# A change to a kernel

A Trainium2 kernel in raw Bass. Each change is traced through the code before it is run; then its result is given, and at the end why.

## The inputs

From the reference program:

~~~python
kernel_name = 'mk_adaln_ffn_d1_seqx_r4_36aad2'
~~~

The reference program's inputs, by name, type and shape:

~~~text
x: float32 [32, 64, 512]
itok_B_1_198: int32 [32]
L0_cond_weights: float32 [200, 64, 64]
L0_ffn_gate_W_packed: int32 [4096, 256]
L0_ffn_gate_scales: float32 [4096, 16]
L0_ffn_up_W_packed: int32 [4096, 256]
L0_ffn_up_scales: float32 [4096, 16]
L0_ffn_down_W_packed: int32 [512, 2048]
L0_ffn_down_scales: float32 [512, 128]
~~~

## The kernel

This version passes the check below. Parts that the changes do not touch are left out, as marked.

~~~python
from contextlib import ExitStack
import concourse.bass as bass
from concourse import mybir
F32 = mybir.dt.float32
F16 = mybir.dt.float16
I32 = mybir.dt.int32
U16 = mybir.dt.uint16
U32 = mybir.dt.uint32
ALU = mybir.AluOpType
ACT = mybir.ActivationFunctionType
AX = mybir.AxisListType
P = 128
G = 4
R = 32
N = 512
LO_UP = 2.0 ** 11
H_EXP = 12
W_EXP = 10
# ... lines 19 to 24 stand in the diff
GATE, UP, DOWN = range(3)
A11, A12, A22, S1, S2, S3, S4 = range(7)
FIRST21, FIRST22 = A22, S1
B11, B21, B22, T4, T1, T2, T3, B12 = range(8)
FACTORS = {1: (A11, B11), 2: (A12, B21), 3: (S4, B22), 4: (A22, T4), 5: (S1, T1), 6: (S2, T2), 7: (S3, T3)}
X, V, Z = range(3)
BANK_OF = {1: V, 6: V, 7: V, 4: V, 2: X, 5: Z, 3: Z}
OPENS = (1, 2, 5)
C22, C11, C21, C12 = range(4)
# ... lines 34 to 43 stand in the diff
FIRST_PRODUCT = {key: n for n, key in enumerate(k for k in FIRST_ORDER if type(k) is tuple)}
SUM = {key: n for n, key in enumerate((q, kind) for q in (C11, C22, C12) for kind in (GATE, UP))}
COPY = {key: n for n, key in enumerate((p, kind) for p in (1, 6, 7) for kind in (GATE, UP))}
KEPT_AT = {1: 0, 6: 1, 7: 2}
QUAD_AT = {C11: 0, C12: 1, C22: 2}
QUAD = {key: n for n, key in enumerate((C11, C22, C21, C12))}
# ... lines 50 to 56 stand in the diff
    SAMPLES, _, D = cond_w.shape
    MLP = gate_q.shape[0]
    TOK = B * D
    TT = TOK // P
    KC = H // P
# ... lines 62 to 64 left out
    SCALES = MLP * H // R // P
# ... lines 66 to 68 left out
    with ctx:
        def sb(name, shape, dt):
            return ctx.enter_context(nc.sbuf_tensor(name, shape, dt))
        def sem(name):
            return ctx.enter_context(nc.semaphore(name))
        acc = sb("acc", [P, TT, H], F32)
        hidden = sb("hidden", [P, 2, OPERANDS, 2, 2, N], F16)
# ... lines 76 to 82 left out
        shifted = sb("shifted", [P, 2, N], I32)
        codes = sb("codes", [P, 2, N], U16)
        w_row = sb("w_row", [P, 2, N], F32)
        w_col = sb("w_col", [P, 4, N], F32)
        w_sum = sb("w_sum", [P, 4, 2, P], F32)
# ... lines 88 to 104 stand in the diff
        inter_unit = sb("inter_unit", [P, 2], F32)
# ... lines 106 to 112 stand in the diff
        held = sb("held", [P, B], I32)
        chan = sb("chan", [P, TT], I32)
        row = sb("row", [P, TT], U32)
        bank = ctx.enter_context(nc.psum_tensor("bank", [P, 8, N], F32))
        all_scales = hidden[:, 1].rearrange("p o s k t -> p (o s k t)")[:, 0:2 * 3 * (SCALES + 1)].bitcast(
            F32).rearrange("p (k s) -> p k s", k=3)
        mix = split[:, 0, 1].rearrange("p q t -> p (q t)").bitcast(F32).rearrange("p (t d) -> p t d", d=D)
# ... lines 120 to 132 stand in the diff
        who_first_loaded = sem("who_first_loaded")
        who_first_held = sem("who_first_held")
        who_loaded = sem("who_loaded")
# ... lines 136 to 164 stand in the diff
        h_lo_done = [sem(f"h_lo_done{j}") for j in range(2)]
        mix_gathered = [sem(f"mix_gathered{k}") for k in range(TT)]
        mix_loaded = [sem(f"mix_loaded{k}") for k in range(4)]
# ... lines 168 to 209 left out
        def raw_of(j, which):
            s, t = {B11: (0, 0), B12: (0, 1), B21: (1, 0), B22: (1, 1)}[which]
            return raw[j][:, 2 * s:2 * s + 2, t * N:(t + 1) * N]
# ... lines 213 to 216 left out
        def operand_half(j, lo, which):
            if which == B12:
                return spare[(2 if j else 0) if not lo else (0 if j else 1)]
            return hidden[:, j, which, lo]
        def load_x(engine, k):
            tiles = slice(k * 2, k * 2 + 2)
            engine.dma_start(acc[:, tiles, :], x_tok[tiles].rearrange("t p h -> p t h")).then_inc(x_loaded[k], 16)
        def load_packed(engine, i, kind):
            words, scale = ((gate_q, gate_s), (up_q, up_s), (down_q, down_s))[kind]
            run = 2 if kind == DOWN else KC
            for g in range(G):
                to = slice(g * R, (g + 1) * R)
                if kind == DOWN:
                    w_from = words[:, i * (2 * G * HP) + g * 2 * HP:i * (2 * G * HP) + (g + 1) * 2 * HP]
                    s_from = scale[:, i * (2 * G) + g * 2:i * (2 * G) + (g + 1) * 2]
                else:
                    w_from = words[i * 2 * P:(i + 1) * 2 * P, g * KC * HP:(g + 1) * KC * HP]
                    s_from = scale[i * 2 * P:(i + 1) * 2 * P, g * KC:(g + 1) * KC]
                engine.dma_start(packed[to, kind, :].rearrange("r (b w) -> r b w", w=run * HP),
                                 w_from.rearrange("(b r) w -> r b w", r=R)).then_inc(packed_loaded[kind], 16)
                engine.dma_start(scales[to, kind, :].rearrange("r (b k) -> r b k", k=run),
                                 s_from.rearrange("(b r) k -> r b k", r=R)).then_inc(packed_loaded[kind], 16)
        def load_mix(sequencer, engine, b):
            tile, side = b // 2, b % 2
# ... lines 241 to 247 stand in the diff
            sp.dma_start(who_first[:, :], itok.rearrange("(o b) -> o b", o=1)).then_inc(who_first_loaded, 16)
            def load(i, kind):
                if i:
# ... lines 251 to 267 stand in the diff
                    load(i, kind)
            for t in range(TT):
                sp.wait_ge(acc_done, TILES * (UNITS - 2) + t + 1)
                sp.dma_start(out_tok[t], acc[:, t, :]).then_inc(stored, 16)
            sp.wait_ge(stored, 16 * TT)
        @block.gpsimd
        def _(pool):
# ... lines 275 to 285 left out
            def scale(i, kind, c):
# ... lines 287 to 295 left out
            def sums(i, kind):
                a1, a2 = (col(i, kind, c).rearrange("p (a k r) -> p k a r", k=KC, r=R) for c in range(2))
                s = [w_sum[:, n].rearrange("p k (a r) -> p k a r", r=R) for n in range(4)]
                done = 4 * (2 * (i - 1) + kind)
# ... lines 300 to 309 left out
            def weights_lo(i, kind):
# ... lines 311 to 326 left out
                nc.gpsimd.tensor_tensor(lo[:, S1:S4 + 1], w_sum[:, :], hi[:, S1:S4 + 1],
                                        ALU.subtract).then_inc(w_lo_done, 1)
                nc.gpsimd.tensor_tensor(
                    lo[:, A22].rearrange("p k (a r) -> p k a r", r=R), a2[:, 2:4],
                    hi[:, A22].rearrange("p k (a r) -> p k a r", r=R), ALU.subtract).then_inc(w_lo_done, 1)
            def down_lo(i, c):
                pool.wait_ge(w_hi_done, half(i, DOWN, c + 1))
                nc.gpsimd.tensor_tensor(
# ... lines 335 to 337 left out
                    ALU.subtract).then_inc(w_lo_done, 1)
            def hidden_lo(j, which):
                pool.wait_ge(h_hi_done[j], operand(which))
                if j and which == B12:
                    pool.wait_ge(product_done, products_before(1))
# ... lines 343 to 349 stand in the diff
            for u in range(UNITS):
                i = u // 2 + 1
                if u == 0:
                    scale(0, DOWN, 0)
                    scale(0, DOWN, 1)
# ... lines 355 to 394 left out
        @block.scalar
        def _(act):
            act.dma_start(who[:, :], itok.rearrange("(o b) -> o b", o=1).to_broadcast([P, B])
# ... lines 398 to 422 stand in the diff
                    act.wait_ge(w_sum_done, 4 * (2 * (i - 1) + kind) + 4)
                    nc.scalar.activation(hi[:, S1:S4 + 1], w_sum[:, :], ACT.Copy).then_inc(w_hi_done, 1)
                    return
                act.wait_ge(w_col_done, piece(i, kind, stage - 1) + 1)
                if i >= 2:
                    act.wait_ge(product_done, products_before(2 * (i - 1)))
                a = col(i, kind, stage - 1).rearrange("p (a k r) -> p k a r", k=KC, r=R)
                if stage == 1 or i == 0:
                    first_block = A11 if stage == 1 else FIRST21
                    nc.scalar.activation(hi[:, first_block:first_block + 2].rearrange("p o k (a r) -> p (o k) a r", r=R), a,
                                         ACT.Copy).then_inc(w_hi_done, 1)
                else:
                    nc.scalar.activation(hi[:, A22].rearrange("p k (a r) -> p k a r", r=R), a[:, 2:4],
                                         ACT.Copy).then_inc(w_hi_done, 1)
            def down_hi(i, c):
                act.wait_ge(w_col_done, piece(i, DOWN, c) + 1)
                if i >= 2:
                    act.wait_ge(tile_done, TILES * 2 * (i - 1))
                to = (slice(None), i % 2, 0, slice(None), slice(c * 256, (c + 1) * 256))
# ... lines 442 to 445 left out
                nc.scalar.activation(w_down[:, i % 2, 2, :, c * 256:(c + 1) * 256], w_down[to], ACT.Copy,
                                     scale=1.0 / LO_UP).then_inc(w_small_done, 1)
            def keep_product(u, n, kind):
# ... lines 449 to 453 left out
                if n == 7:
                    act.wait_ge(inter_lo_done if kind == GATE else inter_done, quad(u - 1, C22))
                nc.scalar.activation(part[:, kind, KEPT_AT[n], :], product_bank(kind, n), ACT.Copy).then_inc(kept_done, 1)
            def gelu(u, q):
                unit = gate_unit[:, u % 2:u % 2 + 1]
                if u < 2 or q == C21:
                    act.wait_ge(product_done, product(u, GATE, 4 if u >= 2 else q))
                    if u:
                        act.wait_ge(inter_lo_done, quad(u - 1, q))
                    to = first[:, :] if q == C21 else part[:, GATE, QUAD_AT[q], :]
                    nc.scalar.activation(to, quad_bank(GATE, q), ACT.Gelu_apprx_tanh, scale=unit).then_inc(gelu_done, 1)
                    return
                act.wait_ge(sum_done, summed(u, q, GATE))
                nc.scalar.activation(part[:, GATE, QUAD_AT[q], :], part[:, GATE, QUAD_AT[q], :], ACT.Gelu_apprx_tanh,
                                     scale=unit).then_inc(gelu_done, 1)
            def inter_hi(u, q):
                act.wait_ge(inter_done, quad(u, q))
                if u >= 2:
                    act.wait_ge(tile_done, TILES * (u - 1))
                source = first[:, :] if q == C21 else part[:, GATE, QUAD_AT[q], :]
# ... lines 474 to 523 stand in the diff
            weights_hi(1, GATE, 2)
            gelu(0, C22)
            hidden_hi(0, T1)
            hidden_hi(0, T2)
            inter_hi(0, C12)
            hidden_hi(0, T3)
            hidden_hi(0, T4)
# ... lines 531 to 538 stand in the diff
            weights_hi(1, UP, 1)
            inter_hi(1, C21)
            weights_hi(1, UP, 2)
            gelu(1, C12)
            weights_hi(1, UP, 3)
# ... lines 544 to 591 left out
        def _(dve):
            dve.wait_ge(who_first_loaded, 16)
            nc.vector.tensor_scalar(held_first[:, :], who_first[:, :], 0.0, float(SAMPLES - 1), ALU.max,
                                    ALU.min).then_inc(who_first_held, 1)
# ... lines 596 to 599 left out
            dve.wait_ge(chan_made, 2)
            for b in range(2):
                side = slice(b * C, (b + 1) * C)
# ... lines 603 to 609 stand in the diff
            def shift(i, kind, t):
                dve.wait_ge(packed_loaded[kind], (i + 1) * (16 * LOADS))
                if i or kind:
                    dve.wait_ge(codes_done, 3 * i + kind)
                source = packed[:, kind, :]
                if kind != DOWN:
                    source = source.rearrange("p (a c w) -> p c a w", a=G, c=2)
                    to = shifted[:, t, :].rearrange("p (c a w) -> p c a w", a=G, c=2)
                else:
                    to = shifted[:, t, :]
# ... lines 620 to 628 left out
            def scale_units(i, kind):
                source = scales[:, kind, :]
                if kind != DOWN:
                    source = source.rearrange("p (a c k) -> p c a k", a=G, c=2)
                    to = scale_now[:, kind, :].rearrange("p (c a k) -> p c a k", a=G, c=2)
                else:
                    to = scale_now[:, kind, :]
                nc.vector.tensor_scalar(to, source, w_factor[:, kind:kind + 1], None, ALU.mult).then_inc(scale_done, 1)
            def scale(i, kind, c):
                dve.wait_ge(codes_done, 3 * i + kind + 1)
                dve.wait_ge(scale_done, 3 * i + kind + 1)
                nc.vector.tensor_tensor(
# ... lines 641 to 643 left out
                    ALU.mult).then_inc(w_row_done, 1)
            def turn(i, kind, c):
# ... lines 646 to 651 left out
                elif i:
                    dve.wait_ge(w_lo_done, half(i - 1, UP, last_stage(i - 1)))
                if kind == DOWN:
                    source, to = w_row[:, c, :], w_col[:, n % 4, :]
                else:
# ... lines 657 to 684 stand in the diff
                nc.vector.tensor_scalar(h_square[:, one], h_top[:, one], h_top[:, one],
                                        2.0 ** -(INTER_EXP + DOWN_EXP), ALU.mult, ALU.mult).then_inc(h_square_done, 1)
                dve.wait_ge(h_factor_done, j + 1)
                nc.vector.scalar_tensor_tensor(
                    inter_unit[:, one], h_factor[:, one],
                    LO_UP * 2.0 ** (INTER_EXP - 2 * (H_EXP + W_EXP) - CODE_EXP), w_factor[:, 0:1], ALU.mult, ALU.mult)
                dve.wait_ge(h_square_done, j + 1)
                nc.vector.tensor_tensor(down_unit[:, one], h_square[:, one], w_product[:, :],
                                        ALU.mult).then_inc(units_ready, 1)
            def differences(j, both):
# ... lines 695 to 701 stand in the diff
                    nc.vector.tensor_tensor(t2, b22, t1, ALU.subtract).then_inc(t_done[j], 1)
# ... lines 703 to 715 stand in the diff
                dve.wait_ge(kept_done, copied(u, copy, kind))
                whole = part[:, kind, QUAD_AT[q], :]
                nc.vector.tensor_tensor(whole, product_bank(kind, n), whole, ALU.add).then_inc(sum_done, 1)
            def inter(u, q):
                dve.wait_ge(gelu_done, quad(u, q))
                unit = inter_unit[:, u % 2:u % 2 + 1]
                gate = first[:, :] if q == C21 else part[:, GATE, QUAD_AT[q], :]
                if u < 2 or q == C21:
                    dve.wait_ge(product_done, product(u, UP, 4 if u >= 2 else q))
                    up = quad_bank(UP, q)
                else:
                    dve.wait_ge(sum_done, summed(u, q, UP))
                    up = part[:, UP, QUAD_AT[q], :]
                nc.vector.scalar_tensor_tensor(gate, gate, unit, up, ALU.mult, ALU.mult).then_inc(inter_done, 1)
            def inter_lo(u, q):
                dve.wait_ge(inter_hi_done, quad(u, q))
                source = first[:, :] if q == C21 else part[:, GATE, QUAD_AT[q], :]
                nc.vector.scalar_tensor_tensor(split[:, 1, u % 2, q, :], split[:, 0, u % 2, q, :], -LO_UP, source,
                                               ALU.mult, ALU.add).then_inc(inter_lo_done, 1)
            def add_down(u, k):
                dve.wait_ge(tile_done, TILES * u + k + 1)
# ... lines 737 to 801 stand in the diff
            hidden_lo(1, B21)
            inter_lo(0, C21)
            turn(1, GATE, 0)
            turn(1, GATE, 1)
# ... lines 806 to 841 left out
            for u in range(2, UNITS):
# ... lines 843 to 895 left out
                if more and not even:
                    turn(i, DOWN, 1)
                add_down(u - 1, 7)
                inter_lo(u, C12)
            for k in range(TILES):
# ... lines 901 to 924 stand in the diff
            def thrice(ps, terms, opens):
                for n, (a_hi, a_lo, b_hi, b_lo, b_hi_for_lo) in enumerate(terms):
                    nc.tensor.matmul(ps, a_hi, b_hi, start=(opens and n == 0), stop=False, skip_group_check=True)
                    nc.tensor.matmul(ps, a_hi, b_lo, start=False, stop=False, skip_group_check=True)
                    made = nc.tensor.matmul(ps, a_lo, b_hi_for_lo, start=False, stop=(n == len(terms) - 1),
                                            skip_group_check=True)
                return made
            def multiply(u, kind, n):
                i, j = u // 2, u % 2
                a, b = FACTORS[n]
                if n == 1:
                    pe.wait_ge(gelu_done if kind == GATE else inter_done, quad(u - 1, C21))
                elif n in (2, 5) and u == 2:
                    pe.wait_ge(gelu_done if kind == GATE else inter_done, quad(1, C22 if n == 2 else C12))
                elif n in (2, 5):
                    pe.wait_ge(sum_done, summed(u - 1, C11 if n == 2 else C12, kind))
                elif n in (6, 7, 4):
                    pe.wait_ge(kept_done, copied(u, {6: 1, 7: 6, 4: 7}[n], kind))
                else:
                    pe.wait_ge(sum_done, summed(u, C22, kind))
# ... lines 945 to 948 left out
                thrice(product_bank(kind, n),
                       [(w_hi[:, i % 2, kind, a, kc], w_lo[:, i % 2, kind, a, kc],
                         hidden[:, j, b, 0, kc], hidden[:, j, b, 1, kc], hidden[:, j, b, 0, kc])
# ... lines 952 to 958 stand in the diff
                if j == 0:
                    pe.wait_ge(w_lo_done, half(0, kind, 1 if q in (C11, C12) else 2))
                for a, b in TERMS[q]:
                    if b in (B11, B21):
                        pe.wait_ge(h_early_lo_done[j], 1 if b == B11 else 2)
                    else:
                        pe.wait_ge(h_lo_done[j], LATE[b] + 1)
                thrice(quad_bank(kind, q),
                       [(w_hi[:, 0, kind, a, kc], w_lo[:, 0, kind, a, kc], operand_half(j, 0, b)[:, kc],
                         operand_half(j, 1, b)[:, kc], operand_half(j, 0, b)[:, kc])
                        for a, b in TERMS[q] for kc in range(2)], True).then_inc(product_done, 1)
            def down(u, k):
# ... lines 971 to 974 left out
                quads = (C11, C21) if k < 4 else (C12, C22)
                if k % 4 == 0:
# ... lines 977 to 983 stand in the diff
                thrice(down_bank(k),
                       [(split[:, 0, u % 2, q, tokens], split[:, 1, u % 2, q, tokens],
# ... lines 986 to 1027 stand in the diff
                else:
                    down(0, what)
            for u in range(2, UNITS):
                for what in UNIT_ORDER:
# ... lines 1032 to 1048 left out
        args.append(nc.dram_tensor(name, a.shape, mybir.dt.from_np(a.dtype), kind="ExternalInput").ap())
# ... lines 1050 to 1052 left out
~~~

## The check

Each version is built for the chip and then run in the instruction-level simulator with its race detector on. The run must end, and the outputs must be finite and agree with the reference within bounds. A version can fail by a data race, a semaphore race, a deadlock, NaN or inf, wrong values, a read of memory that it has not written, or a refusal by the build. The simulator fills memory that was never written with NaN and refuses most reads of bytes that still belong to an earlier tile.

## Change 1, to the kernel above

~~~diff
--- before.py
+++ after.py
@@ -19,6 +19,7 @@
 DOWN_EXP = 12
 INTER_EXP = -13
 LEAST = 2.0 ** -60
+LEAST_FACTOR = 2.0 ** -40
 EXP_BITS = 0x7F800000
 CODE_MASK = 0x8E00
 CODE_EXP = 14
@@ -34,10 +35,11 @@
 QUAD_BANK = {C11: X, C21: V, C12: Z, C22: X}
 TERMS = {C11: ((A11, B11), (A12, B21)), C21: ((FIRST21, B11), (FIRST22, B21)),
          C12: ((A11, B12), (A12, B22)), C22: ((FIRST21, B12), (FIRST22, B22))}
+BOUND = 2.0 * 64.0
 UNIT_ORDER = ((GATE, 1), (UP, 1), 0, (GATE, 2), (UP, 2), 1, (GATE, 6), (UP, 6), 2, (GATE, 7), (UP, 7), 3,
               (GATE, 5), (UP, 5), 4, (GATE, 4), (UP, 4), 5, (GATE, 3), (UP, 3), 6, 7)
-FIRST_ORDER = ((GATE, C11), "last tiles", (GATE, C21), "turn", (UP, C11), "spread", (UP, C21), (GATE, C12),
-               (GATE, C22), (UP, C12), (UP, C22))
+FIRST_ORDER = ("tiles 0", (GATE, C11), (GATE, C21), "tiles 1", "tiles 2", "turn", (UP, C11), "spread", (UP, C21),
+               "tiles 3", (GATE, C12), (GATE, C22), (UP, C12), (UP, C22))
 SECOND_ORDER = (0, 1, (GATE, C11), (GATE, C21), 2, (UP, C11), 3, (UP, C21), 4, (GATE, C12), 5, (GATE, C22), 6,
                 (UP, C12), 7, (UP, C22))
 PRODUCT = {key: n for n, key in enumerate(k for k in UNIT_ORDER if type(k) is tuple)}
@@ -50,7 +52,7 @@
 FIRST_QUAD = {key: n for n, key in enumerate((C11, C21, C12, C22))}
 SPLIT = {key: n for n, key in enumerate((B11, B21, B12, B22, T1, T2, T3, T4))}
 LATE = {key: n for n, key in enumerate((B12, B22, T1, T2, T3, T4))}
-H_ORDER = (4, 5, 0, 1, 6, 7, 2, 3)
+H_BANKS = (((0, 1), (2, 3), (4, 5), (6, 7)), ((2, 3), (6, 7), (2, 5), (6, 7)))
 DIRECT, PRODUCTS, SUMS, QUADS, TILES, OPERANDS = 8, 14, 6, 4, 8, 7
 def build(nc, x, itok, cond_w, gate_q, gate_s, up_q, up_s, down_q, down_s, out):
     B, C, H = x.shape
@@ -88,17 +90,16 @@
         part = sb("part", [P, 2, 3, N], F32)
         first = sb("first", [P, N], F32)
         h_full = sb("h_full", [P, KC, 2 * N], F32)
-        w_max = sb("w_max", [P, 3], F32)
-        w_top = sb("w_top", [P, 3], F32)
+        most = sb("most", [P, 7], F32)
+        top = sb("top", [P, 7], F32)
         w_factor = sb("w_factor", [P, 3], F32)
-        h_max = sb("h_max", [P, 2, TILES // 2 + 1], F32)
-        h_most = sb("h_most", [P, 2], F32)
+        x_max = sb("x_max", [P, 2, TILES // 2 + 1], F32)
+        mix_max = sb("mix_max", [P, 2, 2], F32)
         behind = sb("behind", [P, P], I32)
         identity = sb("identity", [P, P], F32)
-        ones = sb("ones", [3, P], F32)
-        w_largest = sb("w_largest", [3, 1], F32)
-        w_diagonal = sb("w_diagonal", [3, 3], F32)
-        h_largest = sb("h_largest", [1, 2], F32)
+        ones = sb("ones", [5, P], F32)
+        largest = sb("largest", [5, 2], F32)
+        diagonal = sb("diagonal", [5, 2, 5], F32)
         h_top = sb("h_top", [P, 2], F32)
         h_factor = sb("h_factor", [P, 2], F32)
         gate_unit = sb("gate_unit", [P, 2], F32)
@@ -106,7 +107,7 @@
         down_unit = sb("down_unit", [P, 2], F32)
         h_square = sb("h_square", [P, 2], F32)
         w_product = sb("w_product", [P, 1], F32)
-        warm = sb("warm", [3, P], F32)
+        warm = sb("warm", [5, P], F32)
         who_first = sb("who_first", [1, B], I32)
         held_first = sb("held_first", [1, B], I32)
         who = sb("who", [P, B], I32)
@@ -120,13 +121,14 @@
         raw = [h_full, hidden[:, 1, T4:].rearrange("p o s k t -> p (o s k t)").bitcast(F32).rearrange(
             "p (k t) -> p k t", k=KC)]
         spare = [part[:, UP, n, :].bitcast(F16).rearrange("p (k t) -> p k t", k=2) for n in range(3)]
-        rows_ps, all_ps = bank[:, 7, 0:P], bank[:, 7, P:P + 3]
+        rows_ps, all_ps = bank[:, 7, 0:P], bank[:, 7, P:P + 5]
+        w_top = top[:, 0:3]
         def product_bank(kind, n):
             return bank[:, kind * 3 + BANK_OF[n], :]
         def quad_bank(kind, q):
             return bank[:, kind * 3 + QUAD_BANK[q], :]
-        def half_bank(n, b):
-            return bank[:, 2 * n + b, :].rearrange("p (k i d) -> p k i d", k=KC, i=2)
+        def half_bank(j, n, b):
+            return bank[:, H_BANKS[j][n][b], :].rearrange("p (k i d) -> p k i d", k=KC, i=2)
         def down_bank(k):
             return bank[:, 6 + k % 2, :]
         x_loaded = [sem(f"x_loaded{k}") for k in range(TT // 2)]
@@ -136,29 +138,27 @@
         chan_made = sem("chan_made")
         who_held = sem("who_held")
         row_made = sem("row_made")
-        scales_loaded = sem("scales_loaded")
+        scales_loaded = [sem(f"scales_loaded{k}") for k in range(3)]
         least_set = sem("least_set")
         w_max_done = sem("w_max_done")
+        x_max_done = sem("x_max_done")
+        mix_max_done = sem("mix_max_done")
+        bound_done = sem("bound_done")
         behind_made = sem("behind_made")
         identity_made = sem("identity_made")
-        w_max_turned = sem("w_max_turned")
-        w_largest_done = sem("w_largest_done")
-        w_diagonal_done = sem("w_diagonal_done")
-        w_top_done = sem("w_top_done")
-        w_power_done = sem("w_power_done")
+        most_turned = sem("most_turned")
+        largest_done = sem("largest_done")
+        diagonal_done = sem("diagonal_done")
+        top_spread = sem("top_spread")
+        power_done = sem("power_done")
         w_factor_done = sem("w_factor_done")
         h_ready = sem("h_ready")
         h_full_done = sem("h_full_done")
-        h_max_done = sem("h_max_done")
-        h_most_done = sem("h_most_done")
-        h_most_turned = sem("h_most_turned")
-        h_largest_done = sem("h_largest_done")
         h_top_done = sem("h_top_done")
-        h_power_done = sem("h_power_done")
         h_factor_done = sem("h_factor_done")
         h_square_done = sem("h_square_done")
         units_ready = sem("units_ready")
-        h_scaled_done = [sem(f"h_scaled_done{j}") for j in range(2)]
+        h_scaled_done = sem("h_scaled_done")
         t_done = [sem(f"t_done{j}") for j in range(2)]
         h_hi_done = [sem(f"h_hi_done{j}") for j in range(2)]
         h_early_lo_done = [sem(f"h_early_lo_done{j}") for j in range(2)]
@@ -241,7 +241,7 @@
             sample = sequencer.value_load(held_first[0:1, b:b + 1], min_val=0, max_val=SAMPLES - 1)
             engine.dma_start(mix[side * C:(side + 1) * C, tile, :],
                              cond_w[bass.ds(sample, 1)].rearrange("o c d -> (o c) d")
-                             ).then_inc(mix_loaded[tile - 4], 16)
+                             ).then_inc(mix_loaded[tile], 16)
         block = ctx.enter_context(nc.Block())
         @block.sync
         def _(sp):
@@ -251,17 +251,24 @@
                     sp.wait_ge(shift_done, 6 * (i - 1) + 2 * kind + 2)
                     sp.wait_ge(scale_done, 3 * (i - 1) + kind + 1)
                 load_packed(nc.sync, i, kind)
-            for k in (2, 0, 3, 1):
+            def load_scales(kind):
+                sp.dma_start(all_scales[:, kind, 0:SCALES],
+                             (gate_s, up_s, down_s)[kind].rearrange("(p n) k -> p (n k)", p=P)
+                             ).then_inc(scales_loaded[kind], 16)
+            load_x(nc.sync, 0)
+            load_scales(GATE)
+            sp.wait_ge(who_first_held, 1)
+            for b in (0, 1):
+                load_mix(sp, nc.sync, b)
+            for k in (1, 2, 3):
                 load_x(nc.sync, k)
-            for kind, scale in enumerate((gate_s, up_s, down_s)):
-                sp.dma_start(all_scales[:, kind, 0:SCALES],
-                             scale.rearrange("(p n) k -> p (n k)", p=P)).then_inc(scales_loaded, 16)
+            load_scales(UP)
+            load_scales(DOWN)
+            load_packed(nc.sync, 0, GATE)
             load_x(nc.sync, 4)
-            load_x(nc.sync, 5)
-            load_packed(nc.sync, 0, GATE)
-            load_x(nc.sync, 6)
             load_packed(nc.sync, 0, UP)
-            load_x(nc.sync, 7)
+            for k in (5, 6, 7):
+                load_x(nc.sync, k)
             load_packed(nc.sync, 0, DOWN)
             for i in range(1, PAIRS):
                 for kind in (GATE, UP, DOWN):
@@ -343,7 +350,7 @@
                 nc.gpsimd.tensor_tensor(operand_half(j, 1, which), scaled_of(j, which), operand_half(j, 0, which),
                                         ALU.subtract).then_inc(h_lo_done[j], 1)
             pool.wait_ge(row_made, 2)
-            for t in (0, 1, 2, 3) + tuple(range(TILES, TT)):
+            for t in range(4, TT):
                 gather(t, mix_gathered[t])
             weights_lo(0, GATE)
             weights_lo(0, UP)
@@ -398,25 +405,29 @@
                           ).then_inc(who_loaded, 16)
             def keep_half(j, n, b):
                 act.wait_ge(h_ready, TILES * j + 2 * n + b + 1)
-                t = 2 * n if j else H_ORDER[2 * n]
-                nc.scalar.activation(
-                    raw[j][:, :, t * P:(t + 2) * P].rearrange("p k (i b d) -> p k i b d", i=2, b=2)[:, :, :, b],
-                    half_bank(n, b), ACT.Copy).then_inc(h_full_done, 1)
+                to = raw[j][:, :, 2 * n * P:2 * (n + 1) * P].rearrange("p k (i b d) -> p k i b d", i=2, b=2)[:, :, :, b]
+                if j:
+                    nc.scalar.activation(to, half_bank(j, n, b), ACT.Copy).then_inc(h_full_done, 1)
+                else:
+                    nc.scalar.activation(to, half_bank(j, n, b), ACT.Copy,
+                                         scale=h_factor[:, 0:1]).then_inc(h_full_done, 1)
             def hidden_hi(j, which):
-                if which in (B11, B21):
+                if j and which in (B11, B21):
                     nc.scalar.activation(operand_half(j, 0, which), raw_of(j, which), ACT.Copy,
                                          scale=h_factor[:, j:j + 1]).then_inc(h_hi_done[j], 1)
                     return
-                if which in (B12, B22):
-                    act.wait_ge(h_scaled_done[j], 1 if which == B12 else 2)
+                if j and which in (B12, B22):
+                    act.wait_ge(h_scaled_done, 1 if which == B12 else 2)
+                elif which in (B11, B21, B12, B22):
+                    act.wait_ge(h_full_done, TILES // 2 if which in (B11, B21) else TILES)
                 else:
                     act.wait_ge(t_done[j], 4 if j else {T1: 1, T2: 2, T3: 3, T4: 4}[which])
                 nc.scalar.activation(operand_half(j, 0, which), scaled_of(j, which), ACT.Copy).then_inc(h_hi_done[j], 1)
-            def rescale(j, which):
+            def rescale(which):
                 if which in (B11, B21):
-                    act.wait_ge(h_early_lo_done[j], 1 if which == B11 else 2)
-                nc.scalar.activation(raw_of(j, which), raw_of(j, which), ACT.Copy,
-                                     scale=h_factor[:, j:j + 1]).then_inc(h_scaled_done[j], 1)
+                    act.wait_ge(h_early_lo_done[1], 1 if which == B11 else 2)
+                nc.scalar.activation(raw_of(1, which), raw_of(1, which), ACT.Copy,
+                                     scale=h_factor[:, 1:2]).then_inc(h_scaled_done, 1)
             def weights_hi(i, kind, stage):
                 hi = w_hi[:, i % 2, kind]
                 if stage == 3:
@@ -474,50 +485,47 @@
                 nc.scalar.activation(split[:, 0, u % 2, q, :], source, ACT.Copy,
                                      scale=1.0 / LO_UP).then_inc(inter_hi_done, 1)
             act.wait_ge(who_first_held, 1)
-            for b in range(8, 16):
+            for b in range(2, 8):
                 load_mix(act, nc.scalar, b)
             act.wait_ge(identity_made, 1)
             nc.scalar.activation(warm[:, :], ones[:, :], ACT.Gelu_apprx_tanh)
+            act.wait_ge(h_factor_done, 1)
             keep_half(0, 0, 0)
             keep_half(0, 0, 1)
             keep_half(0, 1, 0)
             keep_half(0, 1, 1)
+            hidden_hi(0, B11)
+            hidden_hi(0, B21)
             weights_hi(0, GATE, 1)
             keep_half(0, 2, 0)
             keep_half(0, 2, 1)
-            weights_hi(0, GATE, 2)
             keep_half(0, 3, 0)
             keep_half(0, 3, 1)
+            weights_hi(0, GATE, 2)
             keep_half(1, 0, 0)
             keep_half(1, 0, 1)
+            act.wait_ge(units_ready, 1)
+            gelu(0, C11)
             weights_hi(0, UP, 1)
-            act.wait_ge(h_factor_done, 1)
-            hidden_hi(0, B11)
-            hidden_hi(0, B21)
+            gelu(0, C21)
+            weights_hi(0, UP, 2)
+            hidden_hi(0, B12)
+            hidden_hi(0, B22)
             keep_half(1, 1, 0)
             keep_half(1, 1, 1)
-            weights_hi(0, UP, 2)
-            for which in (B12, B22):
-                rescale(0, which)
-                hidden_hi(0, which)
             keep_half(1, 2, 0)
             keep_half(1, 2, 1)
-            act.wait_ge(units_ready, 1)
-            gelu(0, C11)
-            keep_half(1, 3, 0)
-            keep_half(1, 3, 1)
-            rescale(0, B11)
             down_hi(0, 0)
             down_hi(0, 1)
-            gelu(0, C21)
             inter_hi(0, C11)
             act.wait_ge(h_factor_done, 2)
             hidden_hi(1, B11)
             hidden_hi(1, B21)
-            rescale(0, B21)
             inter_hi(0, C21)
+            keep_half(1, 3, 0)
+            keep_half(1, 3, 1)
             for which in (B12, B22):
-                rescale(1, which)
+                rescale(which)
                 hidden_hi(1, which)
             gelu(0, C12)
             weights_hi(1, GATE, 1)
@@ -531,8 +539,8 @@
             inter_hi(0, C22)
             act.wait_ge(units_ready, 2)
             gelu(1, C11)
-            rescale(1, B11)
-            rescale(1, B21)
+            rescale(B11)
+            rescale(B21)
             weights_hi(1, GATE, 3)
             gelu(1, C21)
             inter_hi(1, C11)
@@ -603,7 +611,8 @@
                 nc.vector.scalar_tensor_tensor(row[side, :], held[side, :].rearrange("p (t b) -> p b t", b=2)[:, b],
                                                float(C), chan[side, :], ALU.mult, ALU.add).then_inc(row_made, 1)
             nc.vector.memset(all_scales[:, :, SCALES:], LEAST).then_inc(least_set, 1)
-            nc.vector.memset(h_max[:, :, TILES // 2:], LEAST).then_inc(least_set, 1)
+            nc.vector.memset(x_max[:, :, TILES // 2:], LEAST_FACTOR).then_inc(least_set, 1)
+            nc.vector.memset(mix_max[:, :, 1:], LEAST_FACTOR).then_inc(least_set, 1)
             nc.vector.memset(ones[:, :], 1.0).then_inc(identity_made, 1)
             dve.wait_ge(behind_made, 1)
             nc.vector.tensor_scalar(identity[:, :], behind[:, :], 0.0, None, ALU.is_equal).then_inc(identity_made, 1)
@@ -657,28 +666,50 @@
                     source = w_row[:, c, :].rearrange("p (a r k) -> p a k r", k=KC, r=R)
                     to = w_col[:, n % 4, :].rearrange("p (a k r) -> p a k r", k=KC, r=R)
                 nc.vector.transpose(to, source).then_inc(w_col_done, 1)
-            def largest_h(j, k):
-                dve.wait_ge(h_full_done, TILES * j + 2 * k + 2)
-                t = 2 * k if j else H_ORDER[2 * k]
-                nc.vector.tensor_reduce(h_max[:, j, k:k + 1], raw[j][:, :, t * P:(t + 2) * P],
-                                        AX.XY, ALU.max, apply_absolute_value=True).then_inc(h_max_done, 1)
-            def most_h(j):
-                dve.wait_ge(h_max_done, TILES // 2 * (j + 1))
-                nc.vector.tensor_reduce(h_most[:, j:j + 1], h_max[:, j, :], AX.X, ALU.max).then_inc(h_most_done, 1)
-            def h_across(j):
-                dve.wait_ge(h_most_turned, j + 1)
-                nc.vector.tensor_reduce(h_largest[:, j:j + 1], rows_ps[0:1], AX.X, ALU.max).then_inc(h_largest_done, 1)
-            def power(top, n, done, count):
-                nc.vector.tensor_scalar(top.bitcast(I32), all_ps[:, 0:n].bitcast(I32), EXP_BITS, None,
-                                        ALU.bitwise_and).then_inc(done, 1)
-                dve.wait_ge(done, count)
+            def largest_scale(kind):
+                dve.wait_ge(scales_loaded[kind], 16)
+                nc.vector.tensor_reduce(most[:, kind:kind + 1], all_scales[:, kind, :], AX.X, ALU.max,
+                                        apply_absolute_value=True).then_inc(w_max_done, 1)
+            def largest_x(j, k):
+                dve.wait_ge(x_loaded[TILES // 2 * j + k], 16)
+                tiles = slice(TILES * j + 2 * k, TILES * j + 2 * k + 2)
+                nc.vector.tensor_reduce(x_max[:, j, k:k + 1], acc[:, tiles, :], AX.XY, ALU.max,
+                                        apply_absolute_value=True).then_inc(x_max_done, 1)
+            def largest_mix(j):
+                for t in range(TILES * j, TILES * (j + 1)):
+                    if t < 4:
+                        dve.wait_ge(mix_loaded[t], 16 * 2)
+                    else:
+                        dve.wait_ge(mix_gathered[t], 16)
+                nc.vector.tensor_reduce(mix_max[:, j, 0:1], mix[:, TILES * j:TILES * (j + 1), :], AX.XY, ALU.max,
+                                        apply_absolute_value=True).then_inc(mix_max_done, 1)
+            def bounds(j):
+                to = 3 + 2 * j
+                dve.wait_ge(x_max_done, TILES // 2 * (j + 1))
+                nc.vector.tensor_reduce(most[:, to:to + 1], x_max[:, j, :], AX.X, ALU.max).then_inc(bound_done, 1)
+                dve.wait_ge(mix_max_done, j + 1)
+                nc.vector.tensor_reduce(most[:, to + 1:to + 2], mix_max[:, j, :], AX.X, ALU.max).then_inc(bound_done, 1)
+            def across(j):
+                n = 2 if j else 5
+                dve.wait_ge(most_turned, j + 1)
+                nc.vector.tensor_reduce(largest[0:n, j:j + 1], rows_ps[0:n], AX.X, ALU.max).then_inc(largest_done, 1)
+                dve.wait_ge(largest_done, j + 1)
+                nc.vector.tensor_scalar(diagonal[0:n, j, 0:n], identity[0:n, 0:n], largest[0:n, j:j + 1], None,
+                                        ALU.mult).then_inc(diagonal_done, 1)
+            def power(j):
+                n = 2 if j else 5
+                dve.wait_ge(top_spread, j + 1)
+                nc.vector.tensor_scalar(top[:, 5 * j:5 * j + n].bitcast(I32), all_ps[:, 0:n].bitcast(I32), EXP_BITS, None,
+                                        ALU.bitwise_and).then_inc(power_done, 1)
+                dve.wait_ge(power_done, j + 1)
             def inverse(to, top, exp, done):
                 nc.vector.tensor_scalar(to.bitcast(I32), top.bitcast(I32), -1.0,
                                         float((254 + exp) << 23), ALU.mult, ALU.add).then_inc(done, 1)
             def h_units(j):
-                one = slice(j, j + 1)
+                one, of = slice(j, j + 1), 3 + 2 * j
+                nc.vector.tensor_scalar(h_top[:, one], top[:, of:of + 1], top[:, of + 1:of + 2], BOUND,
+                                        ALU.mult, ALU.mult).then_inc(h_top_done, 1)
                 dve.wait_ge(h_top_done, j + 1)
-                power(h_top[:, one], 1, h_power_done, j + 1)
                 inverse(h_factor[:, one], h_top[:, one], H_EXP, h_factor_done)
                 nc.vector.tensor_scalar(gate_unit[:, one], h_top[:, one], w_top[:, 0:1], 2.0 ** -(H_EXP + W_EXP),
                                         ALU.mult, ALU.mult)
@@ -695,7 +726,8 @@
                 b11, b12, b21, b22 = (raw_of(j, which) for which in (B11, B12, B21, B22))
                 t1, t2, t3, t4 = (difference(which) for which in (T1, T2, T3, T4))
                 if both == (T1, T2):
-                    dve.wait_ge(h_scaled_done[j], 3)
+                    if j:
+                        dve.wait_ge(h_scaled_done, 3)
                     dve.wait_ge(h_lo_done[0], 6 if j else LATE[B22] + 1)
                     nc.vector.tensor_tensor(t1, b12, b11, ALU.subtract).then_inc(t_done[j], 1)
                     dve.wait_ge(t_done[j], 1)
@@ -703,13 +735,18 @@
                     return
                 dve.wait_ge(t_done[j], 2)
                 nc.vector.tensor_tensor(t3, t2, b11, ALU.subtract).then_inc(t_done[j], 1)
-                dve.wait_ge(h_scaled_done[j], 4)
+                if j:
+                    dve.wait_ge(h_scaled_done, 4)
                 nc.vector.tensor_tensor(t4, b21, t2, ALU.subtract).then_inc(t_done[j], 1)
             def hidden_lo(j, which):
                 dve.wait_ge(h_hi_done[j], operand(which))
-                nc.vector.scalar_tensor_tensor(
-                    operand_half(j, 1, which), raw_of(j, which), h_factor[:, j:j + 1], operand_half(j, 0, which),
-                    ALU.mult, ALU.subtract).then_inc(h_early_lo_done[j], 1)
+                if j:
+                    nc.vector.scalar_tensor_tensor(
+                        operand_half(j, 1, which), raw_of(j, which), h_factor[:, j:j + 1], operand_half(j, 0, which),
+                        ALU.mult, ALU.subtract).then_inc(h_early_lo_done[j], 1)
+                else:
+                    nc.vector.tensor_tensor(operand_half(j, 1, which), raw_of(j, which), operand_half(j, 0, which),
+                                            ALU.subtract).then_inc(h_early_lo_done[j], 1)
             def sum_of(u, q, kind):
                 n, copy = {C11: (2, 1), C22: (5, 7), C12: (3, 6)}[q]
                 dve.wait_ge(product_done, product(u, kind, n))
@@ -737,65 +774,60 @@
                 tile = acc[:, u % 2 * TILES + k, :]
                 nc.vector.scalar_tensor_tensor(tile, down_bank(k), down_unit[:, u % 2:u % 2 + 1], tile,
                                                ALU.mult, ALU.add).then_inc(acc_done, 1)
-            dve.wait_ge(scales_loaded, 16 * 3)
-            dve.wait_ge(least_set, 2)
-            nc.vector.tensor_reduce(w_max[:, :], all_scales, AX.X, ALU.max,
-                                    apply_absolute_value=True).then_inc(w_max_done, 1)
-            largest_h(0, 0)
-            dve.wait_ge(w_max_turned, 1)
-            nc.vector.tensor_reduce(w_largest[:, :], rows_ps[0:3], AX.X, ALU.max).then_inc(w_largest_done, 1)
-            dve.wait_ge(w_largest_done, 1)
-            nc.vector.tensor_scalar(w_diagonal[:, :], identity[0:3, 0:3], w_largest[:, :], None,
-                                    ALU.mult).then_inc(w_diagonal_done, 1)
+            dve.wait_ge(least_set, 3)
+            largest_x(0, 0)
+            largest_scale(GATE)
+            largest_x(0, 1)
+            largest_x(0, 2)
+            largest_x(0, 3)
+            largest_scale(UP)
+            largest_scale(DOWN)
+            largest_mix(0)
+            bounds(0)
+            across(0)
             shift(0, GATE, 0)
             shift(0, GATE, 1)
             mask(0, GATE)
-            dve.wait_ge(w_top_done, 1)
-            power(w_top[:, :], 3, w_power_done, 1)
+            power(0)
             for kind, exp in ((GATE, W_EXP), (UP, W_EXP), (DOWN, DOWN_EXP)):
                 inverse(w_factor[:, kind:kind + 1], w_top[:, kind:kind + 1], exp + CODE_EXP, w_factor_done)
             nc.vector.tensor_scalar(w_product[:, :], w_top[:, 0:1], w_top[:, 1:2], w_top[:, 2:3],
                                     ALU.mult, ALU.mult)
             dve.wait_ge(w_factor_done, 3)
+            h_units(0)
             scale_units(0, GATE)
             scale(0, GATE, 0)
             turn(0, GATE, 0)
-            largest_h(0, 1)
             scale(0, GATE, 1)
             turn(0, GATE, 1)
-            largest_h(0, 2)
+            hidden_lo(0, B11)
+            hidden_lo(0, B21)
             shift(0, UP, 0)
             shift(0, UP, 1)
-            largest_h(0, 3)
-            most_h(0)
             mask(0, UP)
             scale_units(0, UP)
-            h_across(0)
             scale(0, UP, 0)
             turn(0, UP, 0)
             scale(0, UP, 1)
-            h_units(0)
             turn(0, UP, 1)
-            hidden_lo(0, B11)
-            hidden_lo(0, B21)
-            largest_h(1, 0)
+            for k in range(TILES // 2):
+                largest_x(1, k)
+            largest_mix(1)
+            bounds(1)
             shift(0, DOWN, 0)
             shift(0, DOWN, 1)
             mask(0, DOWN)
             scale_units(0, DOWN)
-            largest_h(1, 1)
+            across(1)
             shift(1, GATE, 0)
             shift(1, GATE, 1)
-            largest_h(1, 2)
             turn(0, DOWN, 0)
+            inter(0, C11)
+            power(1)
+            h_units(1)
             turn(0, DOWN, 1)
             mask(1, GATE)
             scale_units(1, GATE)
-            largest_h(1, 3)
-            most_h(1)
-            h_across(1)
-            inter(0, C11)
-            h_units(1)
             inter_lo(0, C11)
             hidden_lo(1, B11)
             inter(0, C21)
@@ -901,24 +933,35 @@
                 add_down(UNITS - 1, k)
         @block.tensor
         def _(pe):
-            def turn_max(maxima, n, made, count, turned):
-                pe.wait_ge(made, count)
-                nc.tensor.matmul(rows_ps[0:n], maxima, identity[:, :], start=True, stop=True).then_inc(turned, 1)
-            def spread(top, n, made, count, done):
-                pe.wait_ge(made, count)
-                nc.tensor.matmul(all_ps[:, 0:n], ones[0:n, :], top, start=True, stop=True).then_inc(done, 1)
+            def turn_most(j):
+                n = 2 if j else 5
+                pe.wait_ge(bound_done, 2 * (j + 1))
+                pe.wait_ge(w_max_done, 3)
+                if j:
+                    pe.wait_ge(h_full_done, TILES + 4)
+                nc.tensor.matmul(rows_ps[0:n], most[:, 5 * j:5 * j + n], identity[:, :],
+                                 start=True, stop=True).then_inc(most_turned, 1)
+            def spread(j):
+                n = 2 if j else 5
+                pe.wait_ge(diagonal_done, j + 1)
+                nc.tensor.matmul(all_ps[:, 0:n], ones[0:n, :], diagonal[0:n, j, 0:n],
+                                 start=True, stop=True).then_inc(top_spread, 1)
             def hidden_tile(j, n, t, i):
                 for kc in range(KC):
                     for b in range(2):
                         side, tile = slice(b * C, (b + 1) * C), j * TILES + t + i
                         made = nc.tensor.matmul(
-                            half_bank(n, b)[:, kc, i],
+                            half_bank(j, n, b)[:, kc, i],
                             acc[side, tile, :].rearrange("p (m k) -> p k m", k=KC)[:, kc],
                             mix[side, tile, :], start=True, stop=True)
                         if kc == KC - 1 and i == 1:
                             made.then_inc(h_ready, 1)
             def second_tile(n, i):
-                pe.wait_ge(h_full_done, 2 * n + 2)
+                pe.wait_ge(h_full_done, (4, TILES, TILES + 2, TILES + 4)[n])
+                if n == 2:
+                    pe.wait_ge(h_full_done, TILES + 2)
+                if n == 3:
+                    pe.wait_ge(power_done, 2)
                 pe.wait_ge(x_loaded[TILES // 2 + n], 16)
                 pe.wait_ge(mix_gathered[TILES + 2 * n + i], 16)
                 hidden_tile(1, n, 2 * n, i)
@@ -952,7 +995,8 @@
                         for kc in range(2)], n in OPENS).then_inc(product_done, 1)
             def multiply_first(j, kind, q):
                 if j == 0 and q != C22:
-                    pe.wait_ge(h_full_done, TILES + kind * 3 + QUAD_BANK[q] + 1)
+                    pe.wait_ge(h_full_done, {(GATE, C11): 2, (GATE, C21): 2, (UP, C11): TILES + 2, (UP, C21): TILES,
+                                             (GATE, C12): TILES + 6, (UP, C12): TILES + 6}[kind, q])
                 else:
                     pe.wait_ge(gelu_done if kind == GATE else inter_done,
                                quad(j, C11) if q == C22 else quad(0, C22 if q == C11 else q))
@@ -977,7 +1021,8 @@
                     for q in quads:
                         pe.wait_ge(inter_lo_done, quad(u, q))
                 if u == 0 and k < 2:
-                    pe.wait_ge(h_power_done, 2)
+                    pe.wait_ge(power_done, 2)
+                    pe.wait_ge(h_full_done, 2 * TILES)
                 if TILES * u + k >= 2:
                     pe.wait_ge(acc_done, TILES * u + k - 1)
                 tokens = slice(k % 4 * P, (k % 4 + 1) * P)
@@ -986,42 +1031,29 @@
                          w_down[:, i % 2, 0, c], w_down[:, i % 2, 1, c], w_down[:, i % 2, 2, c])
                         for c, q in enumerate(quads)], True).then_inc(tile_done, 1)
             pe.wait_ge(identity_made, 2)
-            for n in range(TILES // 2):
-                for i in range(2):
-                    t = H_ORDER[2 * n] + i
-                    if n == 1 and i == 1:
-                        turn_max(w_max[:, :], 3, w_max_done, 1, w_max_turned)
-                    if n == 2 and i == 0:
-                        spread(w_diagonal[:, :], 3, w_diagonal_done, 1, w_top_done)
-                    pe.wait_ge(x_loaded[t // 2], 16)
-                    if t < 4:
-                        pe.wait_ge(mix_gathered[t], 16)
-                    else:
-                        pe.wait_ge(mix_loaded[t - 4], 16 * 2)
-                    if n == 3:
-                        pe.wait_ge(w_power_done, 1)
-                    hidden_tile(0, n, H_ORDER[2 * n], i)
-            second_tile(0, 0)
-            second_tile(0, 1)
-            pe.wait_ge(h_full_done, TILES)
-            turn_max(h_most[:, 0:1], 1, h_most_done, 1, h_most_turned)
-            second_tile(1, 0)
-            spread(h_largest[:, 0:1], 1, h_largest_done, 1, h_top_done)
-            second_tile(1, 1)
-            second_tile(2, 0)
-            second_tile(2, 1)
+            for t in range(TILES):
+                if t == 5:
+                    turn_most(0)
+                if t == 6:
+                    spread(0)
+                    pe.wait_ge(power_done, 1)
+                pe.wait_ge(x_loaded[t // 2], 16)
+                if t < 4:
+                    pe.wait_ge(mix_loaded[t], 16 * 2)
+                else:
+                    pe.wait_ge(mix_gathered[t], 16)
+                hidden_tile(0, t // 2, t // 2 * 2, t % 2)
             for what in FIRST_ORDER:
                 if type(what) is tuple:
                     multiply_first(0, *what)
                 elif what == "turn":
-                    pe.wait_ge(h_full_done, 2 * TILES)
-                    turn_max(h_most[:, 1:2], 1, h_most_done, 2, h_most_turned)
+                    turn_most(1)
                 elif what == "spread":
-                    spread(h_largest[:, 1:2], 1, h_largest_done, 2, h_top_done)
-                else:
-                    pe.wait_ge(h_power_done, 1)
-                    second_tile(3, 0)
-                    second_tile(3, 1)
+                    spread(1)
+                else:
+                    n = int(what[-1])
+                    second_tile(n, 0)
+                    second_tile(n, 1)
             for what in SECOND_ORDER:
                 if type(what) is tuple:
                     multiply_first(1, *what)
~~~

### Trace

1. The diff, hunk by hunk.
 - Constants: `LEAST_FACTOR`, `BOUND`, a new `FIRST_ORDER` with "tiles 0" to "tiles 3", and `H_BANKS` in place of `H_ORDER`.
 - Buffers: `most`/`top` [P,7], `x_max`, `mix_max`, `largest` [5,2], `diagonal` [5,2,5]; `all_ps` becomes 5 columns of bank 7.
 - Semaphores: the maxima chain is renamed, `scales_loaded` becomes a list, `h_scaled_done` a single semaphore.
 - Sync and GpSimd: new load order; tiles 0-3 of `mix` by direct load, 4-15 by gather.
 - ScalarE: `keep_half(0, …)` now scales, `rescale` is for j=1 only, and the order is new.
 - VectorE: the bound comes from the inputs (`largest_x`, `largest_mix`, `bounds`, `across`, `power`) instead of from h.
 - TensorE: `turn_most`, `spread`, `second_tile` and `multiply_first` get new waits.

2. Mix loads. SP loads b=0,1 (tile 0) and ScalarE b=2..7 (tiles 1-3), two increments of 16 on each `mix_loaded[t]`. The readers wait `16 * 2`, the full total. GpSimd gathers 4..15 and the readers of those wait `mix_gathered[t]` 16. Every tile has one writer path and a full-count wait.

3. Maxima for j=0. `most` columns 0-2 come from `largest_scale`, 3 and 4 from `bounds(0)`. `turn_most(0)` waits `bound_done` 2 and `w_max_done` 3, so all five are written. The spare columns of `x_max`, `mix_max` and `all_scales` are set under `least_set` 3, waited by VectorE. `across(0)` waits `most_turned` 1, then its own `largest_done` 1 before using `largest` as a scalar. `power(0)` waits `top_spread` 1 and then `power_done` 1. `h_units(0)` reads `top[:,3]` and `top[:,4]`, both in 5*0..5. For j=1, `bounds` writes `most` 5 and 6, and `power` writes `top` 5 and 6: the indices agree.

4. Is the bound large enough? One h element sums 64 products. Each factor is below twice its power of two, so |h| < 64*4*tx*tm = 256*tx*tm, which is 2*h_top. Scaled by 2^12/h_top that stays below 2^13, inside fp16. The low half keeps ample bits for ordinary sizes. No overflow.

5. PSUM banks, first half. Tiles 0-7 go to banks (0,1), (2,3), (4,5), (6,7). `turn_most(0)` and `spread(0)` use bank 7 at t=5 and t=6, and t=6 waits `power_done` 1, so VectorE has finished with bank 7 before tile 6 writes it.

6. PSUM banks, second half.
 - "tiles 0" uses 2,3: waits `h_full_done` 4, the copies of banks 0-3.
 - `(GATE, C11)` and `(GATE, C21)` use 0 and 1: wait 2.
 - "tiles 1" uses 6,7: waits 8.
 - "tiles 2" uses 2,5: waits 10, which covers `keep_half(1,0,*)`.
 - `turn_most(1)` uses 7: waits 12, `keep_half(1,1,*)`.
 - `(UP, C11)` uses 3: waits 10. `(UP, C21)` uses 4: waits 8.
 - "tiles 3" uses 6,7: waits 12 and `power_done` 2.
 - `(GATE, C12)` and `(UP, C12)` use 2 and 5: wait 14.
 - `down(0, 0)` and `down(0, 1)` use 6 and 7: wait 16.
 Every reuse follows the copy that emptied the bank.

7. Is there a cycle? ScalarE reaches `keep_half(1,1,*)` after `gelu(0, C21)` and the B12/B22 halves; TensorE issues GATE C11, GATE C21 and "tiles 1" before "turn". VectorE's `power(1)` follows `inter(0, C11)`, which needs UP C11; TensorE issues that before "spread". ScalarE's `inter_hi(0, C21)` stands before `keep_half(1,3,*)` and needs UP C21, which precedes "tiles 3". `down_hi(0, 1)` needs `turn(0, DOWN, 1)`, after `power(1)`, which needs "spread", and that needs only `across(1)`. The chain is acyclic over the printed lines.

8. `raw[0]` readers. `keep_half(0, …)` waits nothing itself but follows `act.wait_ge(h_factor_done, 1)`. `hidden_hi(0, B11)` waits `h_full_done` 4, and B12/B22 wait 8. `hidden_lo(0, …)` waits `h_hi_done`. Each same-engine read after a ScalarE copy carries an explicit count.

9. `raw[1]` readers. `hidden_hi(1, B11)` has no `h_full_done` wait. Is it ordered after `keep_half(1,1,1)`? It follows `act.wait_ge(h_factor_done, 2)`. That comes from `h_units(1)`, `power(1)`, `spread(1)`, `across(1)`, `turn_most(1)`, and the last waits `h_full_done` `TILES + 4` = 12. B11 and B21 cover columns 0..511, written by n=0 and n=1, that is counts 9..12. Ordered through the chain.

10. Now `rescale(B12)`. It reads and rewrites `raw_of(1, B12)`: k 0:2, columns 512..1023. Those are written by n=2 (512..767, counts 13, 14) and n=3 (768..1023, counts 15, 16). The code in front is:
 `keep_half(1, 3, 0)`, `keep_half(1, 3, 1)`, then `for which in (B12, B22): rescale(which)`.
 `rescale` waits only `if which in (B11, B21)`. So for B12 there is no wait at all between the last copy and the read of its output.

11. Does anything earlier supply the order? Formerly `h_factor_done` 2 rested on `most_h(1)`, hence on all four `largest_h(1, k)`, hence on `h_full_done` 16. Now it rests on 12 only, and it is waited before `keep_half(1,3,*)` is even issued. The `h_ready` waits 15 and 16 inside `keep_half` tell of TensorE, not of ScalarE's own writes. `hidden_hi(1, B12)` waits `h_scaled_done` 1, after the rescale. Nothing closes it.

12. Does the queue order it? ScalarE is a strict FIFO, but the Trainium skill's VectorE page reports that a same-engine read after write without a semaphore was read stale on trn2, for a ScalarE accumulator output used as the next `scale` too, and that such an edge needs a semaphore. The kernel itself waits its own `h_full_done` in `hidden_hi(0, …)` and its own `h_scaled_done` in `hidden_hi(1, …)`. So the pair `keep_half(1,3,1)` write and `rescale(B12)` read/write of columns 768..1023 is unordered, on every schedule.

13. Remaining places. `rescale(B11)` and `rescale(B21)` wait `h_early_lo_done[1]`, which follows `h_hi_done[1]`. `differences(1)` waits `h_scaled_done` 3 then 4. New tiles add little SBUF, and the new operands are fp32 on VectorE, ScalarE and TensorE, with at most one PSUM input to a VectorE instruction. These hold.

14. Weighing. Banks, counts, indices and the bound hold. The removed dependence of `h_factor_done` 2 on the complete half of h leaves `rescale(B12)` with no wait after ScalarE's own copies to `raw[1]`. The race detector should report that pair in SBUF before any output is compared. The forecast is a data race; the residual doubt is whether back-to-back ScalarE accesses are taken as ordered.

Verdict before the run: it fails with a data race (chance of passing: 10 in 100).

### Result

The version failed with a data race.

~~~text
RaceCondition: Single-core race (core 0)
READ(hidden) without proper synchronization with prior op WRITE(hidden) which is Activation instruction #41, but this READ is only synchronized with Activation instructions through #38.
Prior Instruction I-1712 : ACT Activation wait:S[h_ready]>=15 out=[dt.float32@hidden_set+11008:[[14336, 128], [1024, 4], [128, 2], [1, 64]]] in=[dt.float32@bank_set+3072:[[4096, 128], [1, 512]], 0, 1, 0] func=ActivationFunctionType.Copy  update:S[h_full_done]++1
Current Instruction I-1715 : ACT Activation out=[dt.float32@hidden_set+10752:[[14336, 128], [1024, 2], [1, 512]]] in=[dt.float32@hidden_set+10752:[[14336, 128], [1024, 2], [1, 512]], 0, dt.float32@h_factor_set+1:[[2, 128], [1, 1]], 0] func=ActivationFunctionType.Copy  update:S[h_scaled_done]++1
~~~

## Trying a fix

Steps 10 to 12 found this fault. The WRITE, I-1712, waits `h_ready` 15: `keep_half(1, 3, 0)`, at 11008 = 10240 + 768. The READ, I-1715, is `rescale(B12)`, starting at 10752 = 10240 + 512. `rescale(B22)` lacks the same count; one `else` mends both.

~~~diff
--- before.py
+++ after.py
@@ -427,4 +427,6 @@
                 if which in (B11, B21):
                     act.wait_ge(h_early_lo_done[1], 1 if which == B11 else 2)
+                else:
+                    act.wait_ge(h_full_done, 2 * TILES)
                 nc.scalar.activation(raw_of(1, which), raw_of(1, which), ACT.Copy,
                                      scale=h_factor[:, 1:2]).then_inc(h_scaled_done, 1)
~~~

`h_full_done` reaches 16 only when all eight copies of each half are complete, so both late rescales follow every write to `raw[1]`. The last copies stand earlier in the same queue and depend on nothing behind the new wait, so no cycle is added. No buffer grows. The remaining doubt is a hidden fault: another lost order, or the accuracy under the larger bound, since `INTER_EXP` was left unchanged. A pass is likely. Chance of passing: 83 in 100.

The patched version passed the check.

The run confirms that the `else` wait cures the fault: the race is gone and outputs agree within bounds with `INTER_EXP` unchanged, though the patched version was not run on a chip. The forecast's "every write to `raw[1]`" is too wide: `rescale(B11)` and `rescale(B21)` write it later; the wait covers the `keep_half` copies. The try's "mends both" is too wide as well: only `rescale(B12)` lacked an order, since `rescale(B22)` stands behind the wait of `hidden_hi(1, B12)` for `h_scaled_done` 1, which `rescale(B12)` raises after the copies in the same queue. Its new wait repeats a count already met.

## Why change 1 failed

The deciding rule, borne out by the race report and the passing run: queue order on one engine, TensorE's matmuls apart, does not synchronise a read with an earlier write.

Before the change, `act.wait_ge(h_factor_done, 2)` ordered `rescale(1, B12)` after the copies, because `most_h(1)` needed `largest_h(1, 3)`, which waits for all 16 copies.

Chip harm is unclear, since no chip run is shown: the VectorE page measures stale reads between two VectorE instructions and of a ScalarE accumulator output used as the next `scale`, while this pair is a ScalarE tensor output read as a later ScalarE tensor input.

The trace in hindsight. Steps 10 to 12 decided it, and the passing run of the patched version agrees. Step 12 names `keep_half(1,3,1)`; the message names `keep_half(1, 3, 0)`, which the same missing wait leaves open. Its columns 768..1023 are too wide for one copy: each copy of n=3 writes half of them, in groups of 64.

Step 8 is false where it says "`keep_half(0, …)` waits nothing itself": the function waits `h_ready`, 1 to 8 for j=0. Step 13 calls the new operands fp32, but `power` takes `top` and `all_ps` as `I32` views; this did no harm.

The result settles the doubt in step 14 whether adjacent ScalarE accesses count as ordered: they do not. Step 2 leans on `gather`, whose body is not printed, and step 7 on function bodies that are partly left out.

To carry over. When a value that an engine waits for stops being computed from a buffer, list the accesses of that buffer, on the same engine or another, whose only ordering was that wait, and check that each is still ordered, by a wait of its own, a chain of waits or an explicit drain, after the earlier reads and writes that it has to follow.
